# Two chained attention layers on raw engines: row-maximum buffering, unit scheduling, and the semaphores for residual, x split and context scaling

A Trainium2 kernel in raw Bass, reviewed for correctness before it was run.

## The reference

~~~python
import numpy as np
import jax
import jax.numpy as jnp
def _softmax(x, axis=-1):
    return jax.nn.softmax(x, axis=axis)
def _gelu(x):
    return jax.nn.gelu(x, approximate=True)
def _silu(x):
    return jax.nn.silu(x)
def _sigmoid(x):
    return jax.nn.sigmoid(x)
def _layernorm(x, axis=-1, eps=1e-05):
    m = jnp.mean(x, axis=axis, keepdims=True)
    v = jnp.var(x, axis=axis, keepdims=True)
    return (x - m) / jnp.sqrt(v + eps)
def _scatter_add(tgt, idx, src, axis=0):
    return tgt.at[idx].add(src)
def _segment_sum(src, seg, n):
    return jax.ops.segment_sum(src, seg, n)
kernel_name = 'mk_cond_resid_d2_seqx_r4_496147'
def setup_inputs(seed: int=0):
    np.random.seed(seed)
    _w = jnp.asarray
    def _rec_inputs():
        import jax
        import jax.numpy as jnp
        _rk = jax.random.key(seed)
        x = 7.22e-05 + 1 * jax.random.normal(jax.random.fold_in(_rk, 1), (16, 256, 512), jnp.float32)
        _lenS = 256 - jax.random.randint(jax.random.fold_in(_rk, 7), (16,), 0, max(1, 256 // 4) + 1, jnp.int32)
        _lenS2 = 256 - jax.random.randint(jax.random.fold_in(_rk, 8), (16,), 0, max(1, 256 // 4) + 1, jnp.int32)
        cond_2048 = jax.random.bernoulli(jax.random.fold_in(_rk, 11), 0.5063, (16, 512)).astype(jnp.float32)
        return (x, cond_2048)
    x, cond_2048 = _rec_inputs()
    def _L0_cond_setup():
        import jax, jax.numpy as jnp
        import numpy as np
        NH = 8
        NEG = -1e+30
        key = jax.random.key(seed)
        k1, k2, k3, k4 = jax.random.split(key, 4)
        B, D, T = (4, 256, 512)
        x = jax.random.normal(k1, (B, D, T), dtype=jnp.float32)
        mask = jax.random.randint(k2, (B, T), 0, 2).astype(jnp.float32)
        lim = float(np.sqrt(6.0 / (D + D)))
        Wq = jax.random.uniform(k3, (D, D), dtype=jnp.float32, minval=-lim, maxval=lim)
        Wo = jax.random.uniform(k4, (D, D), dtype=jnp.float32, minval=-lim, maxval=lim)
        return {'x': x, 'mask': mask, 'Wq': Wq, 'Wo': Wo}
    _L0_cond_all = _L0_cond_setup()
    _L0_cond_in = {k: v for k, v in _L0_cond_all.items() if k in ('Wq', 'Wo')}
    del _L0_cond_all
    def _L1_cond_setup():
        import jax, jax.numpy as jnp
        import numpy as np
        import math
        D_MODEL = 256
        NUM_HEAD = 16
        NEG_INF = -1e+30
        key = jax.random.key(seed)
        k_x, k_m, k_q, k_k, k_v = jax.random.split(key, 5)
        B, C, T = (4, D_MODEL, 512)
        x = jax.random.normal(k_x, (B, C, T), dtype=jnp.float32)
        mask = (jax.random.uniform(k_m, (B, T)) < 0.9).astype(jnp.float32)
        limit = math.sqrt(6.0 / (C + C))
        Wq = jax.random.uniform(k_q, (C, C), minval=-limit, maxval=limit, dtype=jnp.float32)
        Wk = jax.random.uniform(k_k, (C, C), minval=-limit, maxval=limit, dtype=jnp.float32)
        Wv = jax.random.uniform(k_v, (C, C), minval=-limit, maxval=limit, dtype=jnp.float32)
        b = jnp.zeros((1,), dtype=jnp.float32)
        return {'x': x, 'mask': mask, 'Wq': Wq, 'Wk': Wk, 'Wv': Wv, 'b': b}
    _L1_cond_all = _L1_cond_setup()
    _L1_cond_in = {k: v for k, v in _L1_cond_all.items() if k in ('Wq', 'Wk', 'Wv', 'b')}
    del _L1_cond_all
    return {'x': x, 'cond_2048': cond_2048, 'L0_cond_Wq': _L0_cond_in['Wq'], 'L0_cond_Wo': _L0_cond_in['Wo'], 'L1_cond_Wq': _L1_cond_in['Wq'], 'L1_cond_Wk': _L1_cond_in['Wk'], 'L1_cond_Wv': _L1_cond_in['Wv'], 'L1_cond_b': _L1_cond_in['b']}
def reference(x, cond_2048, L0_cond_Wq, L0_cond_Wo, L1_cond_Wq, L1_cond_Wk, L1_cond_Wv, L1_cond_b):
    import jax
    import jax.numpy as jnp
    def _L0_cond_ref(x, mask, Wq, Wo):
        import jax, jax.numpy as jnp
        import numpy as np
        NH = 8
        NEG = -1e+30
        B, D, T = x.shape
        dk = D // NH
        scale = 1.0 / jnp.sqrt(jnp.asarray(dk, x.dtype))
        xt = jnp.transpose(x, (0, 2, 1))
        q = xt @ Wq.T
        qh = q.reshape(B, T, NH, dk).transpose(0, 2, 1, 3)
        scores = scale * jnp.einsum('bhqd,bhkd->bhqk', qh, qh)
        cmask = mask[:, None, None, :]
        rmask = mask[:, None, :, None]
        logits = (scores * cmask + (1.0 - cmask) * NEG) * rmask
        attn = jax.nn.softmax(logits, axis=-1)
        ctx = jnp.einsum('bhqk,bhkd->bhqd', attn, qh)
        ctx = ctx.transpose(0, 2, 1, 3).reshape(B, T, D)
        out = ctx @ Wo.T
        return jnp.transpose(out, (0, 2, 1))
    def _L1_cond_ref(x, mask, Wq, Wk, Wv, b):
        import jax, jax.numpy as jnp
        import numpy as np
        import math
        D_MODEL = 256
        NUM_HEAD = 16
        NEG_INF = -1e+30
        B, C, T = x.shape
        H = NUM_HEAD
        Dh = C // H
        def proj(W):
            y = jnp.einsum('oc,bct->bto', W, x)
            return y.reshape(B, T, H, Dh).transpose(0, 2, 1, 3)
        Q, K, V = (proj(Wq), proj(Wk), proj(Wv))
        att = jnp.einsum('bhqd,bhkd->bhqk', Q, K) * (1.0 / math.sqrt(Dh))
        att = att + b[0]
        m = mask[:, None, None, :]
        att = att * m + (1.0 - m) * NEG_INF
        att = jax.nn.softmax(att, axis=-1)
        y = jnp.einsum('bhqk,bhkd->bhqd', att, V)
        y = y.transpose(0, 2, 1, 3).reshape(B, T, C)
        return y.transpose(0, 2, 1)
    x = x + _L0_cond_ref(x, cond_2048, L0_cond_Wq, L0_cond_Wo)
    x = x + _L1_cond_ref(x, cond_2048, L1_cond_Wq, L1_cond_Wk, L1_cond_Wv, L1_cond_b)
    return x
_drawn_inputs = setup_inputs
def setup_inputs(seed=0):
    import zlib
    import numpy as np
    out = dict(_drawn_inputs(seed))
    spreads = {}
    factors = {}
    for name, (base, spread) in spreads.items():
        noise = np.random.default_rng([zlib.crc32(name.encode()), seed]).standard_normal(out[name].shape)
        drawn = base * np.exp(spread * noise) if base else spread * noise
        out[name] = jnp.asarray(drawn.astype(out[name].dtype))
    for name, factor in factors.items():
        out[name] = (out[name] * factor).astype(out[name].dtype)
    return out
~~~

## The kernel before

This version failed with a data race:

~~~text
RaceCondition: Single-core race (core 0)
WRITE(l0_row_max) without proper synchronization with prior op READ(l0_row_max) which is DVE instruction #24, but this WRITE is only synchronized with DVE instructions through #23.
Prior Instruction I-1365 : DVE TensorScalarPtr wait:S[l0_max_neg]>=1 out=[dt.float32r@l0_max_split_set+16:[[32, 128], [1, 16]]] in=[dt.float32@l0_row_max_set:[[16, 128], [1, 16]], -1, dt.float32@l0_max_split_set:[[32, 128], [1, 16]]] op0=AluOpType.mult reverse0=False op1=AluOpType.subtract reverse1=False apply_transpose=False is_tensor_scalar_addr=False is_scalar_tensor_tensor=True is_tensor_tensor_scan=False negate_second_output=False  update:S[l0_max_split_done]++1
Current Instruction I-1367 : DVE TensorReduce wait:S[l0_s_full]>=17 out=[dt.float32@l0_row_max_set:[[16, 128], [1, 1]]] in=[dt.float32@l0_s0_set:[[512, 128], [1, 512]]] op=AluOpType.max axis=AxisListType.X  update:S[l0_max_done]++1
~~~

~~~python
from contextlib import ExitStack
import concourse.bass as bass
from concourse import mybir
F32 = mybir.dt.float32
F32R = mybir.dt.float32r
ALU = mybir.AluOpType
ACT = mybir.ActivationFunctionType
AX = mybir.AxisListType
P = 128
GROUP = 4
NEG = -1e30
PART = 32
MASK_ROW = 3 * PART
MAX_ROW = MASK_ROW + 2
def due(count):
    return not (isinstance(count, int) and count <= 0)
def build_layer(nc, layer, x_in, mask, bias, w_in, w_out, unit_rows, ident_in, x_out):
    B, D, T = x_in.shape
    C = D // P
    first = layer == 0
    H = 8 if first else 16
    DK = D // H
    G = H // GROUP
    KC = T // P
    QC = T // P
    RSCALE = float(DK) ** 0.5
    SCALE = 1.0 / RSCALE
    KINDS = ["Q"] if first else ["Q", "K"]
    MASKED = "Q" if first else "K"
    SOURCE = {"Q": "Q", "K": "K", "V": "Q" if first else "V"}
    QSLOTS = D // PART
    ROWS = MAX_ROW + (2 if first else 4)
    STEPS = G * KC
    HALF = GROUP * (QC // 2)
    order = ["V", "O", "Q"] if first else ["V", "Q", "K"]
    UNITS = {s: (order[s // 2], s % 2) for s in range(6)}
    RAW_LOADS = 3 + (3 if first else 6) + 1 + (1 if first else 0)
    name = lambda s: f"l{layer}_{s}"
    with ExitStack() as ctx:
        def sb(n, shape, dt=F32):
            return ctx.enter_context(nc.sbuf_tensor(name(n), shape, dt))
        def ps(n):
            return ctx.enter_context(nc.psum_tensor(name(n), [P, 512], F32))
        def sem(n):
            return ctx.enter_context(nc.semaphore(name(n)))
        def dram(n, shape):
            return nc.dram_tensor(name(n), shape, F32, kind="Internal").ap()
        parts_dram = {(k, p): dram(f"{k}{p}_parts", (B, D, T)) for k in KINDS for p in ("hi", "lo")}
        mask_rows = dram("mask_rows", (2, B, T))
        keep_rows = dram("keep_rows", (B, T))
        max_rows = dram("max_rows", (B * G, 32, P))
        q_tile = sb("q_tile", [P, 2, QSLOTS, T], F32R)
        k_tile = sb("k_tile", [P, 2, H, T], F32R)
        probs = sb("probs", [P, 2, GROUP, T])
        v_tile = sb("v_tile", [P, 2, KC, H, 32])
        x_tile = sb("x_tile", [P, C, T])
        x_hi = sb("x_hi", [P, 2, C, T], F32R)
        x_lo = sb("x_lo", [P, 2, C, T], F32R)
        mask_b = sb("mask_b", [P, T])
        raw = {k: sb(f"raw_{k}", [P, C, T]) for k in KINDS}
        hi = {k: sb(f"hi_{k}", [P, C, T], F32R) for k in KINDS}
        lo = {k: sb(f"lo_{k}", [P, C, T], F32R) for k in KINDS}
        w_raw = sb("w_raw", [P, C, D])
        w_hi = {k: sb(f"w_hi_{k}", [P, C, D], F32R) for k in w_in}
        w_lo = {k: sb(f"w_lo_{k}", [P, C, D], F32R) for k in w_in}
        ident = sb("ident", [P, P])
        one_col = sb("one_col", [P, 1])
        row_max = sb("row_max", [P, GROUP * QC])
        max_split = sb("max_split", [P, 2 * GROUP * QC])
        max_t = sb("max_t", [2 * GROUP * QC, P])
        keep, mrow, mrow_hi, mrow_lo = (probs[0:B, 0, j] for j in range(4))
        bias_col = sb("bias_col", [B, 2])
        if first:
            w_o = sb("w_o", [P, C, D])
            ones = sb("ones", [P, 32])
            inv_sum = sb("inv_sum", [P, T])
            context = sb("context", [P, C, T])
            resid = sb("resid", [P, C, T])
            x1 = sb("x1", [P, C, T])
        else:
            unit = sb("unit", [P, 2])
            ctx_sb = sb("ctx_sb", [P, T])
            sums_sb = sb("sums_sb", [P, T])
            y_tile = sb("y_tile", [P, G, T])
        s_bank = [ps("s0"), ps("s1")]
        st_bank = [ps("st0"), ps("st1")]
        ctx_bank = [ps("ctx0"), ps("ctx1")]
        proj_bank = ps("proj")
        maxt_bank = ps("maxt")
        w_loaded = sem("w_loaded")
        w_taken = sem("w_taken")
        w_half = sem("w_half")
        w_split = sem("w_split")
        consts_loaded = sem("consts_loaded")
        tiles_set = sem("tiles_set")
        v_set = sem("v_set")
        y_set = sem("y_set")
        q_set = sem("q_set")
        one_set = sem("one_set")
        mrow_step = sem("mrow_step")
        mrow_stored = sem("mrow_stored")
        x_loaded = sem("x_loaded")
        mask_loaded = sem("mask_loaded")
        x_hi_done = sem("x_hi_done")
        x_split = sem("x_split")
        proj_full = {k: sem(f"proj_full_{k}") for k in ("V", "Q", "K", "O")}
        proj_read = {k: sem(f"proj_read_{k}") for k in ("V", "Q", "K", "O")}
        masked = sem("masked")
        hi_done = {k: sem(f"hi_done_{k}") for k in KINDS}
        lo_done = {k: sem(f"lo_done_{k}") for k in KINDS}
        parts_stored = {k: sem(f"parts_stored_{k}") for k in KINDS}
        stack_loaded = sem("stack_loaded")
        s_full = sem("s_full")
        max_done = sem("max_done")
        max_neg = sem("max_neg")
        max_split_done = sem("max_split_done")
        maxt_full = sem("maxt_full")
        maxt_read = sem("maxt_read")
        maxt_stored = sem("maxt_stored")
        maxt_loaded = sem("maxt_loaded")
        st_full = sem("st_full")
        exp_done = sem("exp_done")
        pv_done = sem("pv_done")
        ctx_read = sem("ctx_read")
        inv_done = sem("inv_done")
        sums_done = sem("sums_done")
        scaled = sem("scaled")
        resid_loaded = sem("resid_loaded")
        added = sem("added")
        out_stored = sem("out_stored")
        RESID_LOADS = 1 if first else GROUP
        OUT_STORES = 1 if first else GROUP
        def batches(eng, emit):
            emit(0, 0)
            emit(1, 1)
            with eng.Fori(1, B // 2 - 1) as pair:
                emit(pair * 2, 0)
                emit(pair * 2 + 1, 1)
            emit(B - 2, 0)
            emit(B - 1, 1)
        def exists(n, ahead):
            return not isinstance(n, int) or n + ahead < B
        def max_units(n, par, g):
            for ahead, chunks in ((1, range(QC // 2, QC)), (2, range(QC // 2))):
                m, mp, mg = (n, par, g + ahead) if g + ahead < G else (n + 1, 1 - par, g + ahead - G)
                if g + ahead >= G and not exists(n, 1):
                    continue
                for qc in chunks:
                    for j in range(GROUP):
                        yield m, mp, mg, qc, j
        def first_units():
            for g, chunks in ((0, range(QC)), (1, range(QC // 2))):
                for qc in chunks:
                    for j in range(GROUP):
                        yield 0, 0, g, qc, j
        def units_of_step(n, par, g, c):
            units = list(max_units(n, par, g))
            if c == KC - 1:
                return units[len(units) * c // KC:]
            return units[len(units) * c // KC:len(units) * (c + 1) // KC]
        def completes(u):
            return u[3] == QC - 1 and u[4] == GROUP - 1
        def unit_ahead(kind):
            return {"V": 1, "Q": 2, "K": 2, "O": -1}[kind]
        def unit_of_step(n, s):
            if s not in UNITS:
                return None
            kind, half = UNITS[s]
            m = n + unit_ahead(kind)
            if isinstance(m, int) and not 0 <= m < B:
                return None
            return kind, half, m
        PROLOGUE = [(k, h, m) for m in (0, 1) for k in KINDS for h in range(2)] + [("V", h, 0) for h in range(2)]
        def q_slot(h):
            return h if first else h // 2
        block = ctx.enter_context(nc.Block())
        @block.sync
        def _(sp):
            def load_x(n, par):
                sp.dma_start(x_tile[:, :], x_in[n].rearrange("(c p) t -> p c t", p=P)).then_inc(x_loaded, 16)
            def load_stack(n, par):
                if due(n - 1):
                    sp.wait_ge(pv_done, STEPS * (n - 1))
                sp.dma_start(k_tile[MASK_ROW:MASK_ROW + 2, par].bitcast(F32),
                             mask_rows[:, n].unsqueeze(1).broadcast_to([2, H, T])).then_inc(stack_loaded, 16)
                for k in KINDS:
                    sp.wait_ge(parts_stored[k], 32 * (n + 1))
                for row, part in enumerate(("hi", "lo", "hi")):
                    sp.dma_start(q_tile[row * PART:(row + 1) * PART, par].bitcast(F32),
                                 parts_dram["Q", part][n].rearrange("(s r) t -> r s t", r=PART)).then_inc(stack_loaded, 16)
                for row, part in enumerate(("hi", "hi", "lo")):
                    if first:
                        sp.dma_start(k_tile[row * PART:(row + 1) * PART, par].bitcast(F32),
                                     parts_dram["Q", part][n].rearrange("(s r) t -> r s t", r=PART)).then_inc(stack_loaded, 16)
                    else:
                        src = parts_dram["K", part][n].rearrange("(s two r) t -> two r s t", two=2, r=DK)
                        dst = k_tile[:, par].bitcast(F32).rearrange("p (s two) t -> p two s t", two=2)
                        for odd in range(2):
                            at = row * PART + odd * DK
                            sp.dma_start(dst[at:at + DK, odd], src[odd]).then_inc(stack_loaded, 16)
                if first:
                    sp.dma_start(q_tile[MASK_ROW:MASK_ROW + 2, par].bitcast(F32),
                                 keep_rows[n].unsqueeze(0).unsqueeze(0).broadcast_to([2, H, T])).then_inc(stack_loaded, 16)
            def load_mask(n):
                sp.dma_start(mask_b[:, :], mask[n].unsqueeze(0).broadcast_to([P, T])).then_inc(mask_loaded, 16)
            def store_parts(k, n):
                sp.wait_ge(hi_done[k], 2 * (n + 1))
                sp.dma_start(parts_dram[k, "hi"][n].rearrange("(c p) t -> p c t", p=P), hi[k][:].bitcast(F32)).then_inc(parts_stored[k], 16)
                sp.wait_ge(lo_done[k], 2 * (n + 1))
                sp.dma_start(parts_dram[k, "lo"][n].rearrange("(c p) t -> p c t", p=P), lo[k][:].bitcast(F32)).then_inc(parts_stored[k], 16)
            def move_max(m, mp, g):
                gg = m * G + g
                sp.wait_ge(maxt_read, gg + 1)
                sp.dma_start(max_rows[gg], max_t[:, :]).then_inc(maxt_stored, 16)
                sp.wait_ge(maxt_stored, 16 * (gg + 1))
                if first:
                    dst = q_tile[MAX_ROW:ROWS, mp, g * GROUP:(g + 1) * GROUP]
                    src = max_rows[gg].rearrange("(hl j c) p -> hl j (c p)", hl=2, j=GROUP)
                else:
                    dst = q_tile[MAX_ROW:ROWS, mp, g * 2:(g + 1) * 2]
                    src = max_rows[gg].rearrange("(hl j c) p -> hl j (c p)", hl=4, j=2)
                sp.dma_start(dst.bitcast(F32), src).then_inc(maxt_loaded, 16)
            def load_resid(n):
                if first:
                    if due(n):
                        sp.wait_ge(added, 2 * n)
                    sp.dma_start(resid[:, :], x_in[n].rearrange("(c p) t -> p c t", p=P)).then_inc(resid_loaded, 16)
                else:
                    if due(n):
                        sp.wait_ge(out_stored, 16 * OUT_STORES * n)
                    else:
                        sp.wait_ge(y_set, 1)
                    src = x_in[n].rearrange("(g j r) t -> j r g t", j=GROUP, r=DK)
                    for j in range(GROUP):
                        sp.dma_start(y_tile[32 * j:32 * j + DK], src[j]).then_inc(resid_loaded, 16)
            def store_out(n):
                if first:
                    sp.wait_ge(added, 2 * (n + 1))
                    sp.dma_start(x_out[n].rearrange("(c p) t -> p c t", p=P), x1[:, :]).then_inc(out_stored, 16)
                else:
                    sp.wait_ge(added, G * (n + 1))
                    dst = x_out[n].rearrange("(g j r) t -> j r g t", j=GROUP, r=DK)
                    for j in range(GROUP):
                        sp.dma_start(dst[j], y_tile[32 * j:32 * j + DK]).then_inc(out_stored, 16)
            sp.dma_start(keep[:, :], mask).then_inc(consts_loaded, 16)
            sp.dma_start(bias_col[:, 0:1], bias.unsqueeze(0).broadcast_to([B, 1])).then_inc(consts_loaded, 16)
            sp.dma_start(ident[:, :], ident_in).then_inc(consts_loaded, 16)
            if first:
                sp.dma_start(w_o[:, :], w_out.rearrange("(c p) o -> p c o", p=P)).then_inc(consts_loaded, 16)
            else:
                sp.dma_start(unit[96:128, :], unit_rows).then_inc(consts_loaded, 16)
            sp.dma_start(keep_rows, mask).then_inc(consts_loaded, 16)
            load_x(0, 0)
            load_mask(0)
            for n, k in enumerate(w_in):
                if n:
                    sp.wait_ge(w_split, n)
                sp.dma_start(w_raw[:, :], w_in[k].rearrange("(c p) o -> p c o", p=P)).then_inc(w_loaded, 16)
            sp.wait_ge(x_split, 1)
            load_x(1, 1)
            sp.wait_ge(mrow_step, 4)
            sp.dma_start(mask_rows[0], mrow_hi[:, :]).then_inc(mrow_stored, 16)
            sp.dma_start(mask_rows[1], mrow_lo[:, :]).then_inc(mrow_stored, 16)
            for k in KINDS:
                store_parts(k, 0)
            sp.wait_ge(lo_done[MASKED], 2)
            load_mask(1)
            for k in KINDS:
                store_parts(k, 1)
            sp.wait_ge(mrow_stored, 32)
            sp.wait_ge(consts_loaded, 16 * 5)
            sp.wait_ge(tiles_set, 2)
            if not first:
                sp.wait_ge(q_set, 1)
            load_stack(0, 0)
            move_max(0, 0, 0)
            def batch(n, par):
                if exists(n, 1):
                    load_stack(n + 1, 1 - par)
                if exists(n, 2):
                    sp.wait_ge(x_split, n + 2)
                    load_x(n + 2, par)
                    sp.wait_ge(lo_done[MASKED], 2 * (n + 2))
                    load_mask(n + 2)
                for g in range(G):
                    units = [u for u in max_units(n, par, g) if completes(u)]
                    if g == 0 and due(n):
                        if first:
                            load_resid(n - 1)
                    for m, mp, mg, _, _ in units:
                        move_max(m, mp, mg)
                    if g == 0 and due(n):
                        store_out(n - 1)
                    if g == 0 and not first:
                        load_resid(n)
                    for k in KINDS:
                        last = max(s for s in UNITS if UNITS[s][0] == k)
                        if exists(n, 2) and last // KC == g:
                            store_parts(k, n + 2)
            batches(sp, batch)
            if first:
                load_resid(B - 1)
            store_out(B - 1)
            sp.wait_ge(out_stored, 16 * OUT_STORES * B)
        @block.gpsimd
        def _(pool):
            pool.memset(one_col[:, :], 1.0).then_inc(one_set, 1)
            pool.wait_ge(one_set, 1)
            if first:
                pool.memset(ones[:, :], 1.0).then_inc(one_set, 1)
                pool.wait_ge(one_set, 2)
                pool.memset(q_tile[96:128].bitcast(F32), 1.0).then_inc(tiles_set, 1)
                pool.memset(k_tile[96:128].bitcast(F32), 1.0).then_inc(tiles_set, 1)
                pool.wait_ge(tiles_set, 2)
            else:
                pool.memset(v_tile[:, :], 1.0).then_inc(v_set, 1)
                pool.memset(y_tile[:, :], 0.0).then_inc(y_set, 1)
                pool.wait_ge(v_set, 1)
                pool.wait_ge(y_set, 1)
                pool.memset(q_tile[96:128].bitcast(F32), 1.0).then_inc(q_set, 1)
                pool.wait_ge(q_set, 1)
            def split_x(n, par):
                pool.wait_ge(x_loaded, 16 * (n + 1))
                if due(n - 1):
                    pool.wait_ge(proj_full["V"], 2 * (n - 1))
                pool.tensor_tensor(x_hi[:, par], x_tile[:, :], one_col[:, :].unsqueeze(2).broadcast_to([P, C, T]), ALU.mult).then_inc(x_hi_done, 1)
                pool.wait_ge(x_hi_done, n + 1)
                pool.tensor_tensor(x_lo[:, par], x_tile[:, :], x_hi[:, par].bitcast(F32), ALU.subtract).then_inc(x_split, 1)
            def split_unit(k, half, n):
                if k == MASKED:
                    pool.wait_ge(mask_loaded, 16 * (n + 1))
                    pool.wait_ge(proj_read[k], 2 * n + half + 1)
                    pool.tensor_tensor(raw[k][:, half], raw[k][:, half], mask_b[:, :], ALU.mult).then_inc(masked, 1)
                    pool.wait_ge(masked, 2 * n + half + 1)
                pool.wait_ge(hi_done[k], 2 * n + half + 1)
                if due(n):
                    pool.wait_ge(parts_stored[k], 32 * n)
                pool.tensor_tensor(lo[k][:, half], raw[k][:, half], hi[k][:, half].bitcast(F32), ALU.subtract).then_inc(lo_done[k], 1)
            def add_resid(n, g):
                pool.wait_ge(inv_done, n * G + g + 1)
                pool.tensor_tensor(ctx_sb[:, :], ctx_sb[:, :], sums_sb[:, :], ALU.mult).then_inc(scaled, 1)
                pool.wait_ge(scaled, n * G + g + 1)
                pool.wait_ge(resid_loaded, 16 * RESID_LOADS * (n + 1))
                pool.tensor_tensor(y_tile[:, g], ctx_sb[:, :], y_tile[:, g], ALU.add).then_inc(added, 1)
            split_x(0, 0)
            for k in KINDS:
                for half in range(2):
                    split_unit(k, half, 0)
            split_x(1, 1)
            for k in KINDS:
                for half in range(2):
                    split_unit(k, half, 1)
            def batch(n, par):
                if not first and due(n):
                    add_resid(n - 1, G - 1)
                if exists(n, 2):
                    split_x(n + 2, par)
                for g in range(G):
                    if not first and g > 0:
                        add_resid(n, g - 1)
                    for c in range(KC):
                        unit_here = unit_of_step(n, g * KC + c)
                        if unit_here and unit_here[0] in KINDS:
                            split_unit(*unit_here)
            batches(pool, batch)
            if not first:
                add_resid(B - 1, G - 1)
        @block.scalar
        def _(act):
            def read_unit(kind, half, n):
                act.wait_ge(proj_full[kind], 2 * n + half + 1)
                if due(n):
                    act.wait_ge(lo_done[kind], 2 * n)
                act.activation(raw[kind][:, half], proj_bank[:, :], ACT.Copy).then_inc(proj_read[kind], 1)
            def read_v(half, n, par):
                act.wait_ge(proj_full["V"], 2 * n + half + 1)
                if due(n - 1):
                    act.wait_ge(pv_done, STEPS * (n - 1))
                act.activation(v_tile[:, par, 2 * half:2 * half + 2, :, 0:DK],
                               proj_bank[:, :].rearrange("p (c h d) -> p c h d", c=2, h=H), ACT.Copy).then_inc(proj_read["V"], 1)
            def take_hi(kind, half, n):
                if kind == MASKED:
                    act.wait_ge(masked, 2 * n + half + 1)
                else:
                    act.wait_ge(proj_read[kind], 2 * n + half + 1)
                if due(n):
                    act.wait_ge(parts_stored[kind], 32 * n)
                act.activation(hi[kind][:, half], raw[kind][:, half], ACT.Copy).then_inc(hi_done[kind], 1)
            def read_max(m, g):
                gg = m * G + g
                act.wait_ge(maxt_full, gg + 1)
                if due(gg):
                    act.wait_ge(maxt_stored, 16 * gg)
                act.activation(max_t[:, :], maxt_bank[0:2 * GROUP * QC, 0:P], ACT.Copy).then_inc(maxt_read, 1)
            def read_context(gg, par):
                act.wait_ge(pv_done, KC * (gg + 1))
                if due(gg):
                    act.wait_ge(added, gg)
                act.activation(ctx_sb[:, :], ctx_bank[par][:, :], ACT.Copy).then_inc(ctx_read, 1)
            if not first:
                act.wait_ge(v_set, 1)
            for kind, half, n in PROLOGUE:
                if kind == "V":
                    read_v(half, n, 0)
                else:
                    read_unit(kind, half, n)
                    take_hi(kind, half, n)
            read_max(0, 0)
            def batch(n, par):
                late = None
                for g in range(G):
                    done = [u for u in max_units(n, par, g) if completes(u)]
                    for c in range(KC):
                        step = n * STEPS + g * KC + c
                        for j in range(GROUP):
                            act.wait_ge(st_full, GROUP * step + j + 1)
                            if j == 0 and due(step - 1):
                                act.wait_ge(pv_done, step - 1)
                            act.activation(probs[:, (g * KC + c) % 2, j], st_bank[j % 2][:, :], ACT.Exp, scale=SCALE).then_inc(exp_done, 1)
                        if late:
                            take_hi(*late)
                            late = None
                        if not first and c == 0 and due(n * G + g):
                            read_context(n * G + g - 1, (g - 1) % 2)
                        unit_here = unit_of_step(n, g * KC + c)
                        if unit_here and unit_here[0] == "V":
                            read_v(unit_here[1], unit_here[2], 1 - par)
                        elif unit_here and unit_here[0] in KINDS:
                            read_unit(*unit_here)
                            late = unit_here
                        if c == KC // 2 and done:
                            read_max(done[0][0], done[0][2])
                if late:
                    take_hi(*late)
            batches(act, batch)
            if not first:
                read_context(B * G - 1, (G - 1) % 2)
        @block.vector
        def _(dve):
            for n, k in enumerate(w_in):
                dve.wait_ge(w_loaded, 16 * (n + 1))
                dve.tensor_copy(w_hi[k][:, :], w_raw[:, :]).then_inc(w_half, 1)
                dve.wait_ge(w_half, n + 1)
                dve.tensor_tensor(w_lo[k][:, :], w_raw[:, :], w_hi[k][:, :].bitcast(F32), ALU.subtract).then_inc(w_split, 1)
            dve.wait_ge(consts_loaded, 16 * 5)
            dve.tensor_scalar(bias_col[:, 1:2], bias_col[:, 0:1], 0.0 if first else RSCALE, None, ALU.mult).then_inc(mrow_step, 1)
            dve.tensor_scalar(mrow[:, :], keep[:, :], -NEG * RSCALE, NEG * RSCALE, ALU.mult, ALU.add).then_inc(mrow_step, 1)
            dve.wait_ge(mrow_step, 2)
            if not first:
                dve.scalar_tensor_tensor(out=mrow[:, :], in0=keep[:, :], scalar=bias_col[:, 1:2], in1=mrow[:, :],
                                         op0=ALU.mult, op1=ALU.add).then_inc(w_taken, 1)
                dve.wait_ge(w_taken, 1)
            dve.tensor_copy(mrow_hi[:, :].bitcast(F32R), mrow[:, :]).then_inc(mrow_step, 1)
            dve.wait_ge(mrow_step, 3)
            dve.tensor_tensor(mrow_lo[:, :].bitcast(F32R), mrow[:, :], mrow_hi[:, :], ALU.subtract).then_inc(mrow_step, 1)
            if not first:
                dve.memset(k_tile[0:96].bitcast(F32), 0.0).then_inc(tiles_set, 1)
                for odd in range(2):
                    view = k_tile[96:128].rearrange("p q (s two) t -> p (q s) two t", two=2)
                    last = dve.tensor_copy(view[:, :, odd], unit[96:128, odd:odd + 1].unsqueeze(2).broadcast_to([32, H, T]))
                last.then_inc(tiles_set, 1)
            def maximum(m, g, qc, j):
                n = ((m * G + g) * QC + qc) * GROUP + j
                dve.wait_ge(s_full, n + 1)
                col = j * QC + qc if first else (j % 2) * 2 * QC + (j // 2) * QC + qc
                dve.tensor_reduce(row_max[:, col:col + 1], s_bank[j % 2][:, :], AX.X, ALU.max).then_inc(max_done, 1)
            def split_max(m, g):
                gg = m * G + g
                dve.wait_ge(max_done, GROUP * QC * (gg + 1))
                if due(gg):
                    dve.wait_ge(maxt_full, gg)
                outer = 1 if first else 2
                view = max_split[:, :].rearrange("p (o hl r) -> p hl o r", o=outer, hl=2)
                src = row_max[:, :].rearrange("p (o r) -> p o r", o=outer)
                dve.tensor_scalar(view[:, 0].bitcast(F32R), src, -1.0, None, ALU.mult).then_inc(max_neg, 1)
                dve.wait_ge(max_neg, gg + 1)
                dve.scalar_tensor_tensor(out=view[:, 1].bitcast(F32R), in0=src, scalar=-1.0, in1=view[:, 0],
                                         op0=ALU.mult, op1=ALU.subtract).then_inc(max_split_done, 1)
            def scale_context(n, g):
                gg = n * G + g
                dve.wait_ge(pv_done, KC * (gg + 1))
                dve.reciprocal(inv_sum[:, :], ctx_bank[1][:, :]).then_inc(inv_done, 1)
                dve.wait_ge(inv_done, gg + 1)
                if due(n):
                    dve.wait_ge(proj_full["O"], 2 * n)
                dve.tensor_tensor(context[:, g], ctx_bank[0][:, :], inv_sum[:, :], ALU.mult).then_inc(ctx_read, 1)
            def invert_sums(gg):
                dve.wait_ge(ctx_read, gg + 1)
                if due(gg):
                    dve.wait_ge(scaled, gg)
                dve.reciprocal(sums_sb[:, :], ctx_sb[:, :])
                dve.drain()
                dve.stream_shuffle(sums_sb[:, :], sums_sb[:, :], [i % DK + DK for i in range(32)]).then_inc(inv_done, 1)
            def add_resid(half, n):
                dve.wait_ge(resid_loaded, 16 * (n + 1))
                dve.wait_ge(proj_full["O"], 2 * n + half + 1)
                if due(n):
                    dve.wait_ge(out_stored, 16 * n)
                dve.tensor_tensor(x1[:, half], proj_bank[:, :], resid[:, half], ALU.add).then_inc(proj_read["O"], 1)
                dve.wait_ge(proj_read["O"], 2 * n + half + 1)
                dve.tensor_copy(bias_col[:, 1:2], bias_col[:, 0:1]).then_inc(added, 1)
            for m, mp, g, qc, j in first_units():
                maximum(m, g, qc, j)
                if completes((m, mp, g, qc, j)):
                    split_max(m, g)
            def batch(n, par):
                for g in range(G):
                    for c in range(KC):
                        for u in units_of_step(n, par, g, c):
                            maximum(u[0], *u[2:])
                            if completes(u):
                                split_max(u[0], u[2])
                        if first and c == 0:
                            if g > 0:
                                scale_context(n, g - 1)
                            elif due(n):
                                scale_context(n - 1, G - 1)
                        if not first and c == 1 and due(n * G + g):
                            invert_sums(n * G + g - 1)
                        unit_here = unit_of_step(n, g * KC + c)
                        if unit_here and unit_here[0] == "O":
                            add_resid(*unit_here[1:])
            batches(dve, batch)
            if first:
                scale_context(B - 1, G - 1)
                for half in range(2):
                    add_resid(half, B - 1)
            else:
                invert_sums(B * G - 1)
        @block.tensor
        def _(pe):
            tenant = [None]
            def project(kind, half, n, par):
                if tenant[0]:
                    pe.wait_ge(*tenant[0])
                if kind == "O":
                    pe.wait_ge(ctx_read, G * (n + 1))
                    for c in range(C):
                        last = pe.matmul(proj_bank[:, :], w_o[:, c, half * P:(half + 1) * P], context[:, c], start=c == 0, stop=c == C - 1)
                    last.then_inc(proj_full["O"], 1)
                else:
                    pe.wait_ge(x_split, n + 1)
                    w = SOURCE[kind]
                    pairs = [(x_hi, w_hi[w]), (x_lo, w_hi[w]), (x_hi, w_lo[w])]
                    if kind == "V":
                        for t in range(2):
                            token = (2 * half + t) * P
                            for i, (c, (x, wp)) in enumerate((c, pr) for c in range(C) for pr in pairs):
                                last = pe.matmul(proj_bank[:, t * D:(t + 1) * D], x[:, par, c, token:token + P], wp[:, c], start=i == 0, stop=i == 3 * C - 1)
                    else:
                        for i, (c, (x, wp)) in enumerate((c, pr) for c in range(C) for pr in pairs):
                            last = pe.matmul(proj_bank[:, :], wp[:, c, half * P:(half + 1) * P], x[:, par, c], start=i == 0, stop=i == 3 * C - 1)
                    last.then_inc(proj_full[kind], 1)
                tenant[0] = (proj_read[kind], 2 * n + half + 1)
            def scores(m, mp, g, qc, j):
                n = ((m * G + g) * QC + qc) * GROUP + j
                h = g * GROUP + j
                if g == 0 and qc == 0 and j == 0:
                    pe.wait_ge(stack_loaded, 16 * RAW_LOADS * (m + 1))
                if due(n - 1):
                    pe.wait_ge(max_done, n - 1)
                pe.matmul(s_bank[j % 2][:, :], q_tile[0:MAX_ROW, mp, q_slot(h), qc * P:(qc + 1) * P],
                          k_tile[0:MAX_ROW, mp, h], start=True, stop=True).then_inc(s_full, 1)
            def transpose_max(m, g):
                gg = m * G + g
                pe.wait_ge(max_split_done, gg + 1)
                if due(gg):
                    pe.wait_ge(maxt_read, gg)
                pe.matmul(maxt_bank[0:2 * GROUP * QC, 0:P], max_split[:, :], ident[:, :], start=True, stop=True).then_inc(maxt_full, 1)
            def scores_t(n, par, g, c, j):
                unit_no = GROUP * (n * STEPS + g * KC + c) + j
                h = g * GROUP + j
                if c == 0 and j == 0:
                    pe.wait_ge(maxt_loaded, 16 * (n * G + g + 1))
                if due(unit_no - 1):
                    pe.wait_ge(exp_done, unit_no - 1)
                pe.matmul(st_bank[j % 2][:, :], k_tile[0:ROWS, par, h, c * P:(c + 1) * P],
                          q_tile[0:ROWS, par, q_slot(h)], start=True, stop=True).then_inc(st_full, 1)
            def attend(n, par, g, c):
                step = n * STEPS + g * KC + c
                gg = n * G + g
                pe.wait_ge(exp_done, GROUP * (step + 1))
                if c == 0:
                    pe.wait_ge(proj_read["V"], 2 * (n + 1))
                    if due(gg if first else gg - 1):
                        pe.wait_ge(ctx_read, gg if first else gg - 1)
                bank = ctx_bank[0 if first else g % 2]
                for j in range(GROUP):
                    last = pe.matmul(bank[32 * j:32 * j + 32, :], v_tile[:, par, c, g * GROUP + j],
                                     probs[:, (g * KC + c) % 2, j], start=c == 0, stop=c == KC - 1)
                if first:
                    for j in range(GROUP):
                        last = pe.matmul(ctx_bank[1][32 * j:32 * j + 32, :], ones[:, :],
                                         probs[:, (g * KC + c) % 2, j], start=c == 0, stop=c == KC - 1)
                last.then_inc(pv_done, 1)
            pe.wait_ge(w_split, len(w_in))
            pe.wait_ge(consts_loaded, 16 * 5)
            pe.wait_ge(tiles_set, 2)
            if not first:
                pe.wait_ge(q_set, 1)
            for kind, half, n in PROLOGUE:
                project(kind, half, n, n)
            for u in first_units():
                scores(*u)
                if completes(u):
                    transpose = u
            transpose_max(0, 0)
            def batch(n, par):
                if not isinstance(n, int) or n == B - 2:
                    if par == 0:
                        tenant[0] = (proj_read[KINDS[-1]], 2 * (n + 1) + 2)
                for g in range(G):
                    pending = None
                    for c in range(KC):
                        units = units_of_step(n, par, g, c)
                        for j in range(GROUP):
                            for u in units[len(units) * j // GROUP:len(units) * (j + 1) // GROUP]:
                                scores(*u)
                                if completes(u):
                                    pending = (u[0], u[2])
                            scores_t(n, par, g, c, j)
                        if c > 0:
                            attend(n, par, g, c - 1)
                        elif g > 0:
                            attend(n, par, g - 1, KC - 1)
                        elif due(n):
                            attend(n - 1, 1 - par, G - 1, KC - 1)
                        unit_here = unit_of_step(n, g * KC + c)
                        if unit_here:
                            kind, half, m = unit_here
                            project(kind, half, m, 1 - par if kind == "V" else par)
                        if c == KC // 2 and pending:
                            transpose_max(*pending)
                            pending = None
            batches(pe, batch)
            attend(B - 1, 1, G - 1, KC - 1)
            if first:
                for half in range(2):
                    project("O", half, B - 1, 0)
def build(nc, x, mask, wq0_t, wo0_t, wq1_t, wk1_t, wv1_t, bias, unit_rows, ident, out):
    x1 = nc.dram_tensor("x1_scratch", x.shape, F32, kind="Internal").ap()
    build_layer(nc, 0, x, mask, bias, {"Q": wq0_t}, wo0_t, None, ident, x1)
    build_layer(nc, 1, x1, mask, bias, {"Q": wq1_t, "K": wk1_t, "V": wv1_t}, None, unit_rows, ident, out)
def kernel(x, cond_2048, L0_cond_Wq, L0_cond_Wo, L1_cond_Wq, L1_cond_Wk, L1_cond_Wv, L1_cond_b):
    import concourse.bacc as bacc
    import numpy as np
    from concourse.bass_utils import run_bass_kernel_spmd
    unit_rows = np.zeros((32, 2), np.float32)
    unit_rows[2:4, 0] = 1.0
    unit_rows[4:6, 1] = 1.0
    arrays = {
        "x": np.ascontiguousarray(x),
        "mask": np.ascontiguousarray(cond_2048),
        "wq0_t": np.ascontiguousarray(np.transpose(L0_cond_Wq)),
        "wo0_t": np.ascontiguousarray(np.transpose(L0_cond_Wo)),
        "wq1_t": np.ascontiguousarray(np.transpose(L1_cond_Wq)),
        "wk1_t": np.ascontiguousarray(np.transpose(L1_cond_Wk)),
        "wv1_t": np.ascontiguousarray(np.transpose(L1_cond_Wv)),
        "bias": np.ascontiguousarray(L1_cond_b),
        "unit_rows": unit_rows,
        "ident": np.eye(P, dtype=np.float32),
    }
    nc = bacc.Bacc("TRN2", target_bir_lowering=False, num_devices=1)
    args = [nc.dram_tensor(f"in_{k}", a.shape, F32, kind="ExternalInput").ap() for k, a in arrays.items()]
    args.append(nc.dram_tensor("out", arrays["x"].shape, F32, kind="ExternalOutput").ap())
    build(nc, *args)
    result = run_bass_kernel_spmd(nc, [{f"in_{k}": a for k, a in arrays.items()}], core_ids=[0])
    return result.results[0]["out"]
~~~

## The change

The kernel runs two residual attention layers over 16 batches, with hand-placed semaphores on five engines. Row maxima are computed ahead of the transposed scores, split into hi/lo parts and fed back as extra contraction rows. This revision gives `row_max` two slots by group parity, so the next group's maxima can be written while the previous group is being split. It also fixes the units per step at four, adds waits where an engine reuses its own buffers, and signals layer 0's residual add directly through `proj_read["O"]`.

~~~diff
--- before.py
+++ after.py
@@ -64,9 +64,9 @@
         w_hi = {k: sb(f"w_hi_{k}", [P, C, D], F32R) for k in w_in}
         w_lo = {k: sb(f"w_lo_{k}", [P, C, D], F32R) for k in w_in}
         ident = sb("ident", [P, P])
         one_col = sb("one_col", [P, 1])
-        row_max = sb("row_max", [P, GROUP * QC])
+        row_max = sb("row_max", [P, 2, GROUP * QC])
         max_split = sb("max_split", [P, 2 * GROUP * QC])
         max_t = sb("max_t", [2 * GROUP * QC, P])
         keep, mrow, mrow_hi, mrow_lo = (probs[0:B, 0, j] for j in range(4))
         bias_col = sb("bias_col", [B, 2])
@@ -153,12 +153,10 @@
                 for qc in chunks:
                     for j in range(GROUP):
                         yield 0, 0, g, qc, j
         def units_of_step(n, par, g, c):
-            units = list(max_units(n, par, g))
-            if c == KC - 1:
-                return units[len(units) * c // KC:]
-            return units[len(units) * c // KC:len(units) * (c + 1) // KC]
+            per = GROUP * QC
+            return list(max_units(n, par, g))[per * c // KC:per * (c + 1) // KC]
         def completes(u):
             return u[3] == QC - 1 and u[4] == GROUP - 1
         def unit_ahead(kind):
             return {"V": 1, "Q": 2, "K": 2, "O": -1}[kind]
@@ -222,9 +220,9 @@
                 sp.dma_start(dst.bitcast(F32), src).then_inc(maxt_loaded, 16)
             def load_resid(n):
                 if first:
                     if due(n):
-                        sp.wait_ge(added, 2 * n)
+                        sp.wait_ge(proj_read["O"], 2 * n)
                     sp.dma_start(resid[:, :], x_in[n].rearrange("(c p) t -> p c t", p=P)).then_inc(resid_loaded, 16)
                 else:
                     if due(n):
                         sp.wait_ge(out_stored, 16 * OUT_STORES * n)
@@ -234,9 +232,9 @@
                     for j in range(GROUP):
                         sp.dma_start(y_tile[32 * j:32 * j + DK], src[j]).then_inc(resid_loaded, 16)
             def store_out(n):
                 if first:
-                    sp.wait_ge(added, 2 * (n + 1))
+                    sp.wait_ge(proj_read["O"], 2 * (n + 1))
                     sp.dma_start(x_out[n].rearrange("(c p) t -> p c t", p=P), x1[:, :]).then_inc(out_stored, 16)
                 else:
                     sp.wait_ge(added, G * (n + 1))
                     dst = x_out[n].rearrange("(g j r) t -> j r g t", j=GROUP, r=DK)
@@ -322,8 +320,9 @@
             def split_x(n, par):
                 pool.wait_ge(x_loaded, 16 * (n + 1))
                 if due(n - 1):
                     pool.wait_ge(proj_full["V"], 2 * (n - 1))
+                    pool.wait_ge(x_split, n - 1)
                 pool.tensor_tensor(x_hi[:, par], x_tile[:, :], one_col[:, :].unsqueeze(2).broadcast_to([P, C, T]), ALU.mult).then_inc(x_hi_done, 1)
                 pool.wait_ge(x_hi_done, n + 1)
                 pool.tensor_tensor(x_lo[:, par], x_tile[:, :], x_hi[:, par].bitcast(F32), ALU.subtract).then_inc(x_split, 1)
             def split_unit(k, half, n):
@@ -460,26 +459,30 @@
                     last = dve.tensor_copy(view[:, :, odd], unit[96:128, odd:odd + 1].unsqueeze(2).broadcast_to([32, H, T]))
                 last.then_inc(tiles_set, 1)
             def maximum(m, g, qc, j):
                 n = ((m * G + g) * QC + qc) * GROUP + j
+                if qc == 0 and j == 0 and due(m * G + g - 1):
+                    dve.wait_ge(max_split_done, m * G + g - 1)
                 dve.wait_ge(s_full, n + 1)
                 col = j * QC + qc if first else (j % 2) * 2 * QC + (j // 2) * QC + qc
-                dve.tensor_reduce(row_max[:, col:col + 1], s_bank[j % 2][:, :], AX.X, ALU.max).then_inc(max_done, 1)
+                dve.tensor_reduce(row_max[:, g % 2, col:col + 1], s_bank[j % 2][:, :], AX.X, ALU.max).then_inc(max_done, 1)
             def split_max(m, g):
                 gg = m * G + g
                 dve.wait_ge(max_done, GROUP * QC * (gg + 1))
                 if due(gg):
                     dve.wait_ge(maxt_full, gg)
                 outer = 1 if first else 2
                 view = max_split[:, :].rearrange("p (o hl r) -> p hl o r", o=outer, hl=2)
-                src = row_max[:, :].rearrange("p (o r) -> p o r", o=outer)
+                src = row_max[:, g % 2].rearrange("p (o r) -> p o r", o=outer)
                 dve.tensor_scalar(view[:, 0].bitcast(F32R), src, -1.0, None, ALU.mult).then_inc(max_neg, 1)
                 dve.wait_ge(max_neg, gg + 1)
                 dve.scalar_tensor_tensor(out=view[:, 1].bitcast(F32R), in0=src, scalar=-1.0, in1=view[:, 0],
                                          op0=ALU.mult, op1=ALU.subtract).then_inc(max_split_done, 1)
             def scale_context(n, g):
                 gg = n * G + g
                 dve.wait_ge(pv_done, KC * (gg + 1))
+                if due(gg):
+                    dve.wait_ge(ctx_read, gg)
                 dve.reciprocal(inv_sum[:, :], ctx_bank[1][:, :]).then_inc(inv_done, 1)
                 dve.wait_ge(inv_done, gg + 1)
                 if due(n):
                     dve.wait_ge(proj_full["O"], 2 * n)
@@ -496,10 +499,8 @@
                 dve.wait_ge(proj_full["O"], 2 * n + half + 1)
                 if due(n):
                     dve.wait_ge(out_stored, 16 * n)
                 dve.tensor_tensor(x1[:, half], proj_bank[:, :], resid[:, half], ALU.add).then_inc(proj_read["O"], 1)
-                dve.wait_ge(proj_read["O"], 2 * n + half + 1)
-                dve.tensor_copy(bias_col[:, 1:2], bias_col[:, 0:1]).then_inc(added, 1)
             for m, mp, g, qc, j in first_units():
                 maximum(m, g, qc, j)
                 if completes((m, mp, g, qc, j)):
                     split_max(m, g)
~~~

## The check

The check is the build for the chip, then a run in the instruction-level simulator with its race detector on. The run must end, and the outputs must be finite and agree with the reference within bounds. The ways it can end:

A. it passes
B. a data race: two accesses to the same memory (SBUF, PSUM or DRAM) that nothing orders, a PSUM bank conflict among them
C. a semaphore race: a wait that different increments can meet, or an increment or clear that is not ordered with a wait and can change what the wait sees
D. deadlock or hang: instructions wait on each other for ever, whether the build finds the cycle, the simulator stops, or the run times out
E. NaN or inf turns up in an output or on the way
F. wrong values: finite, but they differ from the reference by more than the check allows
G. a read of memory that was never written or still holds another tile's data, or an access out of bounds
H. the build refuses the kernel: no space, an operand or instruction that the hardware rules do not allow, or a check of the builder such as low-precision accumulation
I. the chip stops the program with an error

## The review, before the run

**`row_max`, the reported race.** Group gg writes slot `g % 2`. G is 2 or 4, so this equals gg % 2. The slot's earlier readers are the two ops of `split_max(gg-2)`, and the second one raises `max_split_done` to gg-1. The first unit of each group waits `max_split_done, m * G + g - 1`, which is that value. For gg = 0 and 1 `due` is false and the slots are fresh. That split is earlier in DVE order, so the wait cannot block forever. `split_max` still waits `max_done` at 16(gg+1).

**`max_split`.** `maxt_full >= gg` orders the rewrite after the PE read. The PE had itself waited on `max_split_done`, so DVE's earlier read of `view[:, 0]` is covered too.

**Unit schedule.** `per = 16`, so every step takes 4 units. A full list completes a group at index 7, which is c = 1; `pending` is consumed at c = 2, and ACT runs `read_max` at c = 2. At n = 15 the shortened lists hold 8 units (layer 0 g = 0, layer 1 g = 2) and also complete at c = 1. The old proportional slicing would have completed them at c = 3, after the only transpose point. PE and DVE use the same function, so their order matches the unit number in `s_full` and `max_done`.

**Layer 0 residual.** Only DVE raises `proj_read["O"]`, twice per batch.
- `load_resid(n)` waits 2n, so both halves of `resid` were consumed.
- `store_out(n)` waits 2(n+1), and `add_resid` waits `out_stored, 16 * n` before rewriting `x1`.
- `added` has no waiter left in layer 0; its remaining waits sit in layer 1 paths.

SP issues `move_max` before it blocks in `store_out(n-1)`, so PE's next group gets its max rows.

**Extra self-waits.** `x_split >= n-1` and `ctx_read >= gg` name counts already issued earlier by the same engine. Neither can deadlock, and they cover reuse of `x_hi` and `inv_sum`.

**Other reuse.**
- `probs`: `pv_done >= step-1` frees the slot of step-2. The aliases `keep` and `mrow*` are finished before the first exp, because SP waits `mrow_stored, 32` before the DMA behind `maxt_loaded`.
- `q_tile`/`k_tile`: load N waits `pv_done, STEPS*(N-1)`. By then PE has also waited for stack N-1, so no later load can satisfy an earlier count. Stack 1 is held behind `move_max(0,0,0)`. Loads per batch are 8 and 10, matching `RAW_LOADS`.
- `raw`, `hi`, `lo`: `lo_done >= 2n` and `parts_stored >= 32n`.
- `proj_bank`: `tenant` is reset at the loop head and at n = 14 to the last Q/K read, 2(n+1)+2.
- `ctx_bank`: layer 0 waits `ctx_read >= gg`; layer 1 uses two banks and gg-1. The four heads occupy separate 32-partition quadrants, so their starts do not clear each other, by the zero-region rule on the Trainium skill's PSUM page.
- Layer 1 `ctx_sb`, `sums_sb`, `y_tile`: the chain `ctx_read`, `inv_done`, `scaled`, `added` closes. ACT's late `take_hi(K)` needs Pool's `add_resid(n,0)`, which needs DVE at c = 1; ACT's c = 1 exps precede that wait, so there is no cycle.

**Layout and numerics.** The layer 1 column `(j%2)*8 + (j//2)*4 + qc` matches `(o hl r)` and the DMA's `hl=4, j=2`. The unit rows select 98–99 or 100–101. Masked layer 0 queries give zero logits and a uniform softmax. The extra slot costs 64 bytes per partition; layer 1 totals about 206,100 bytes, within roughly 208 KiB usable.

**Least trusted.** `invert_sums` separates `reciprocal` from the in-place `stream_shuffle` only with `dve.drain()`. The Trainium skill's PSUM page says a drain waits for the engine to go fully idle, so this should order them. The previous run stopped in layer 0 before reaching it.

Chances: A 70, B 12, C 2, D 6, E 1, F 5, G 1, H 2, I 1.

Forecast: A

## The result

The version passed the check.

## Why

**The reported race.** The message names two DVE ops. The prior one waits `S[l0_max_neg]>=1`, so it is the second op of `split_max(0, 0)`. The current one waits `S[l0_s_full]>=17`, so it is unit 16, the first maximum of group 1. It wrote the `row_max` that the split reads, with no wait that covers that read, and DVE program order did not count as ordering.

Now `row_max[:, g % 2, col:col + 1]` sends group 1 to a fresh slot. G is 2 or 4, so `g % 2` equals the parity of gg = m*G+g.

Group gg reuses the slot of group gg-2. Before its first maximum `dve.wait_ge(max_split_done, m * G + g - 1)` asks for gg-1, the count after `split_max(gg-2)`. That op was issued earlier on DVE. A wait for gg+1 would hang: this maximum comes first in DVE's code, and the `split_max(gg)` that would raise the count comes after it.

The evidence does not settle whether the slots alone would have sufficed. `split_max(1)` also waits on later DVE ops before slot 0 is reused. Slots without the wait: not run.

**Units per step.** `per = GROUP * QC` is 16, four units a step, so a group completes at index 7, in c = 1. PE consumes `pending` at `c == KC // 2`, which is c = 2.

The old slicing would have broken layer 0 at n = 15, g = 0. Eight units in twos complete at c = 3, after PE's only transpose point, and `pending` is dropped. ACT's `read_max` at c = 2 would wait for `maxt_full` 32, which no PE instruction raises. The earlier run stopped long before that: not run.

**Max rows to the transposed scores.** SP does not wait on `maxt_loaded`, so two loads might have mixed their increments. They do not. `read_max` for group gg+1 comes after ACT's exps at c = 2 of group gg. Those need `scores_t`, whose first call in the group waited `maxt_loaded, 16 * (n * G + g + 1)`. Load gg has landed before load gg+1 is issued.

**Layer 0 residual.** Only DVE raises `proj_read["O"]`, twice a batch, on the op that reads `resid` and the bank and writes `x1`. `load_resid(n)` waits 2n, `store_out(n)` waits 2(n+1), and `out_stored, 16 * n` guards the rewrite of `x1`. A count one short in `store_out` would let it read `x1` with the second half unfinished. The dropped `bias_col` copy existed only to raise `added`, and every remaining wait on `added` is in a layer 1 path.

**Buffers reused on one engine.** `ctx_read >= gg` orders the next `reciprocal` into `inv_sum` after the multiply that read it. `x_split >= n-1` orders the rewrite of `x_hi[:, par]` after Pool's subtraction two batches back. Both counts come from earlier ops on the same engine, so neither can hang. The first run shows that the detector reports this kind of pair on DVE. Whether these two would have been reported without the waits: not run.

**In-place shuffle in layer 1.** `dve.drain()` stands between `reciprocal` and `stream_shuffle`. The pass shows that the detector accepts it.

**Not settled.** One passing run covers all edits together, so it does not rank them. The margin between outputs and bounds is not shown.

## On a chip

The pass does not show how a chip rounds the `F32R` writes that the hi/lo splits rest on, and nothing shown settles that. The Trainium skill's page "VectorE: DVE Perf Modes" reports stale reads on trn2 when a DVE op reads what the op just before it wrote and no semaphore stands between them, so waits such as those on `max_neg` and `inv_done` matter there as well. The waits that this change adds order a write after a read, a case for which that page gives no measurement. The pair in `invert_sums` rests on `dve.drain()`, and no chip run is shown for it.

## The review in hindsight

The forecast was right. The deciding step was the slot count: "the second one raises `max_split_done` to gg-1. The first unit of each group waits `max_split_done, m * G + g - 1`, which is that value." The second useful step was taking the shortened lists at n = 15 through the new slicing, where it found that the old version would have missed the transpose point.

Two gaps are real, though neither changes the answer. The review treats the new wait as what protects the slot, without noticing that `split_max(gg-1)` already waits on later DVE ops before the slot returns. It also does not work out why two `maxt_loaded` transfers can never be in flight together. The order of `read_max` after the exps shows that.

`dve.drain()` was a fair choice for least trusted, since the earlier run shown had not reached it.

## What to carry to other kernels

When a race report names two ops of one engine, do not count program order as ordering: look for every buffer that engine rewrites, and for a semaphore raised by its last reader. When a buffer gets slots by parity, check that the group count keeps the parity across batches, and that the wait names the split two groups back, already issued on that engine. When work is sliced over steps, run the shortened lists of the last trip through the slicing and check that each completion comes before the point that consumes it.
